# A change to a kernel

A Trainium2 kernel in raw Bass. Each change is traced through the code before it is run; then its result is given, and at the end why.

## The inputs

From the reference program:

~~~python
kernel_name = 'mk_prb_d2_jaxref_r8_79d5a0'
~~~

The reference program's inputs, by name, type and shape:

~~~text
L0_attn_hidden_states: float32 [1, 1024, 512]
L0_attn_Wq: float32 [512, 512]
L0_attn_Wkv: float32 [512, 32]
L0_attn_Wo: float32 [512, 512]
L0_ffn_qweight: int32 [8, 512, 16]
L0_ffn_lut4: float32 [512, 16]
L0_ffn_lut8: float32 [512, 256]
L0_ffn_bias: float32 [512]
L1_attn_wq: float32 [4096, 512]
L1_attn_wk: float32 [1024, 512]
L1_attn_wv: float32 [1024, 512]
L1_attn_wo: float32 [512, 4096]
L1_ffn_gate_w: float32 [1376, 512]
L1_ffn_up_w: float32 [1376, 512]
L1_ffn_down_w: float32 [512, 1376]
L1_ffn_gate_a: float32 [16, 512]
L1_ffn_gate_b: float32 [1376, 16]
L1_ffn_up_a: float32 [16, 512]
L1_ffn_up_b: float32 [1376, 16]
L1_ffn_down_a: float32 [16, 1376]
L1_ffn_down_b: float32 [512, 16]
~~~

## The kernel

This version passes the check below. Parts that the changes do not touch are left out, as marked.

~~~python
from contextlib import ExitStack
import concourse.bass as bass
from concourse import mybir
ALU = mybir.AluOpType
ACT = mybir.ActivationFunctionType
AX = mybir.AxisListType
F32 = mybir.dt.float32
F32R = mybir.dt.float32r
BF16 = mybir.dt.bfloat16
F16 = mybir.dt.float16
I32 = mybir.dt.int32
P = 128
S, D = 1024, 512
ST, DT, BLK = S // P, D // P, 512
NB = S // BLK
# ... lines 16 to 21 left out
QT = H0 * HD0 // P
NQ = QT * NB
QRING = 4
KPARTS = (0, 0, 1, 1, 2, 2, 0)
# ... lines 26 to 29 left out
H1, KV1, HD1 = 32, 8, 128
G1 = H1 // KV1
FH, RANK = 1376, 16
FT = -(-FH // P)
FLAST = FH - (FT - 1) * P
RS, RROWS = 32, 96
BEGIN = 2 * P
class Count:
    def __init__(self, sem):
        self.sem, self.n = sem, 0
    def inc(self, ins, by=1):
# ... lines 41 to 43 left out
def products(pe, out, left, right, first, last):
    (lh, ll), (rh, rl) = left, right
    pe.matmul(out, lh, rh, start=first, stop=False)
    pe.matmul(out, lh, rl, start=False, stop=False)
    return pe.matmul(out, ll, rh, start=False, stop=last)
# ... lines 49 to 54 left out
            "resid": sb("resid", [P, ST, D], F32),
            "xth": sb("xth", [P, DT, S], F32R),
            "xtl": sb("xtl", [P, DT, S], F32R),
# ... lines 58 to 72 left out
        def sem(n):
            return ctx.enter_context(nc.semaphore(name + n))
        self.x, self.xn, self.bank = keep["resid"], xn, bank
        self.xth, self.xtl, self.identf = keep["xth"], keep["xtl"], keep["identf"]
# ... lines 77 to 79 left out
        self.step = sem("norm_step")
        self.sd_ready = sem("sd_ready")
        self.xn_ready, self.turned = sem("xn_ready"), sem("turned")
        self.high_ready, self.low_ready = sem("high_ready"), sem("low_ready")
    def low(self, nc, dve, st):
        dve.wait_ge(self.turned, st + 1)
        dve.wait_ge(self.high_ready, st + 1)
        nc.vector.tensor_tensor(self.xtl[:, :, st * P:(st + 1) * P], self.bank(st).rearrange("p (c s) -> p c s", c=DT),
                                self.xth[:, :, st * P:(st + 1) * P].bitcast(F32), ALU.subtract).then_inc(self.low_ready, 1)
    def vector(self, nc, dve, arrived, meanwhile=lambda: None, lows=ST):
        step = Count(self.step)
# ... lines 91 to 135 left out
def interleave(main, side):
    out, at = [], 0
    for i, step in enumerate(main):
        out.append(step)
        want = (i + 1) * len(side) // len(main)
        out += side[at:want]
        at = want
    return out
def layer0(nc, a, keep):
    ctx = ExitStack()
    with ctx:
        def sb(name, shape, dt=F32):
            return ctx.enter_context(nc.sbuf_tensor(name, shape, dt))
        def sem(name):
            return ctx.enter_context(nc.semaphore(name))
        resid, xth, xtl = keep["resid"], keep["xth"], keep["xtl"]
        identf, identb, masku = keep["identf"], keep["identb"], keep["masku"]
        ps = ctx.enter_context(nc.psum_tensor("ps0", [P, 8, 512], F32))
        def bank(b):
            return ps[:, b % 8, :]
# ... lines 156 to 170 left out
        negm = sb("negm", [P, 2, H0])
# ... lines 172 to 190 left out
            def sbl(name, shape, dt=F32):
                return late.enter_context(nc.sbuf_tensor(name, shape, dt))
# ... lines 193 to 234 left out
        ACCB, TURNB = 6, 7
# ... lines 236 to 604 left out
        def _(dve):
# ... lines 606 to 750 left out
            def normalise(t, hg):
                u = hg + (HG0 * t - 1)
                dve.wait_ge(acc_turned, u + 1)
                src = ps[:, TURNB, 0:P].rearrange("p (h d) -> p h d", h=4)
# ... lines 755 to 770 left out
            def group(t, hg):
# ... lines 772 to 820 left out
            with dve.If(some > 0):
                step = Count(rare_step)
                dve.wait_ge(luth_in, 16)
                dve.wait_ge(x1_ready, ST)
                def chained(ins):
                    dve.wait_ge(rare_step, step.inc(ins))
# ... lines 827 to 837 left out
                base, per = step.n, 2 * DT + 1
# ... lines 839 to 900 left out
W_RING, RAW_RING = 3, 2
TILES = ST + 1
# ... lines 903 to 961 stand in the diff
        def sb(name, shape, dt=F32):
            return ctx.enter_context(nc.sbuf_tensor(name, shape, dt))
        def sem(name):
            return ctx.enter_context(nc.semaphore(name))
        resid, xth, xtl = keep["resid"], keep["xth"], keep["xtl"]
        identf, identb, masku = keep["identf"], keep["identb"], keep["masku"]
        ps = ctx.enter_context(nc.psum_tensor("ps1", [P, 8, 512], F32))
        def bank(b):
            return ps[:, b % 8, :]
        qth, qtl = sb("qth", [P, G1, S], F32R), sb("qtl", [P, G1, S], F32R)
        kth, ktl = sb("kth", [P, S], F32R), sb("ktl", [P, S], F32R)
        k0h, k0l = sb("k0h", [P, 2 * P], F32R), sb("k0l", [P, 2 * P], F32R)
# ... lines 974 to 979 left out
        cos, sin = (keep["raw"][:, 2 * i:2 * i + 2, :].rearrange("p b c -> p (b c)") for i in range(2))
        kscale, tscale = sb("kscale", [P, P]), sb("tscale", [P, P])
        negm, rowsum, rinv = sb("negm1", [P, NHEADS]), sb("rowsum", [P, NHEADS]), sb("rinv", [P, NHEADS])
        norm = Norm(nc, ctx, keep, "l1_", None, bank)
        with ExitStack() as early:
            norm.xn = early.enter_context(nc.sbuf_tensor("xn1", [P, ST, D], F32))
        with ExitStack() as late:
# ... lines 987 to 993 stand in the diff
        vth, vtl = (keep["rot"][:, 2 * NB * BLK:3 * NB * BLK].bitcast(F16)[:, i * S:(i + 1) * S] for i in range(2))
        const_in = sem("c1_in")
        raw_in = [sem(f"raw_in{i}") for i in range(RAW_RING)]
        w_split, w_high = sem("w_split"), sem("w_high")
# ... lines 998 to 1005 stand in the diff
        next_in = [sem(f"next_in{i}") for i in range(3)]
        cleared, waited = sem("cleared"), sem("waited")
        block = ctx.enter_context(nc.Block())
        first, more, final = first_steps(), group_steps(True), group_steps(False)
        CHUNKS = NCHUNK + G1
        def length(j):
            return PAIRS[j][0] + 1
        def head(n):
# ... lines 1014 to 1025 stand in the diff
            return ps[:, 2 * (n % 2):2 * (n % 2) + 2, :].rearrange("p b c -> p (b c)")
        def shift(t):
            return P if (t + 1) % (BLK // P) == 1 and t else 0
# ... lines 1029 to 1036 stand in the diff
                    step(s, g)
                    if late_step and i >= lag:
                        late_step(steps[i - lag], g)
                if late_step:
                    for s in steps[max(0, len(steps) - lag):]:
                        late_step(s, g)
            go(first, -1)
            with eng.Fori(0, KV1 - 1) as g:
# ... lines 1045 to 1054 stand in the diff
                r = k % RAW_RING
                src = a["w1"][g, c] if c < NCHUNK else a["wo1"][g, c - NCHUNK]
                sp.dma_start(raw[:, r, :], src).then_inc(raw_in[r], 16)
# ... lines 1058 to 1070 left out
            def turn_v(g):
                sp.wait_ge(vt_low, 2 * g + 2)
                sp.sem_inc(waited, 1)
                sp.wait_ge(av_unit, g * NUNIT + 1)
                sp.sem_inc(waited, 1)
# ... lines 1076 to 1105 stand in the diff
                    load_chunk(sp, a, keep["raw"], j, j, which, P, next_in[j])
            araw = keep["araw"]
# ... lines 1108 to 1113 left out
            for r in range(3):
                for which, name in enumerate(("gate", "up")):
                    sp.dma_start(keep["rot"][RS * r:RS * r + RANK, which * BEGIN:(which + 1) * BEGIN], a[name + "_b"][:, 0:BEGIN]).then_inc(next_in[2], 16)
            sp.wait_ge(next_in[0], 48)
            sp.wait_ge(next_in[1], 48)
            sp.wait_ge(next_in[2], 16 * 10)
# ... lines 1120 to 1125 stand in the diff
                    norm.tensor(nc, pe, range(EARLY, ST))
                    pe.wait_ge(norm.low_ready, ST)
                if f < 4:
                    if isinstance(g, int) and g == 0:
                        if f == 0:
# ... lines 1131 to 1147 stand in the diff
                j, i = divmod(n, 2)
                t, p = PAIRS[j]
                h = 2 * p + i
# ... lines 1151 to 1158 stand in the diff
                out = qk_banks(n)[:, shift(t):2 * BLK]
                cut = BLK - shift(t)
                for c0, c1 in ((0, min(cut, width)), (cut, width)):
# ... lines 1162 to 1166 left out
            def av(u, g):
                j, k = UNITS[u]
                t = PAIRS[j][0]
                if k == 0:
                    pe.wait_ge(o_low, g * NPAIR + max(1, j))
# ... lines 1172 to 1188 stand in the diff
            def step(s, g):
                kind, i = s
                if kind == "proj":
                    proj(i, g + 1)
                elif kind == "qk":
# ... lines 1194 to 1198 left out
                elif kind == "out":
                    out(i, g)
            pe.wait_ge(cleared, 2)
            walk(pe, step)
        @block.scalar
# ... lines 1204 to 1212 stand in the diff
                        act.wait_ge(v_turned, gg * 32)
                    for b in range(NB):
                        nc.scalar.activation(vth[:, b * BLK:(b + 1) * BLK], bank(2 + b), ACT.Copy, scale=vscale[:].bitcast(F32)).then_inc(vt_high, 1)
                elif kind == "av":
                    j, k = UNITS[i]
                    t, p = PAIRS[j]
                    if k + 2 > t:
# ... lines 1220 to 1223 left out
                        nc.scalar.activation(oth[:, ab, 2 * p:2 * p + 2, :], ps[:, 6 + j % 2, 0:2 * P].rearrange("p (h q) -> p h q", h=2),
                                             ACT.Copy, scale=vback[:, 1:2].bitcast(F32)).then_inc(o_high, 1)
            def late_step(s, g):
                kind, n = s
                if kind in ("qk", "qknext"):
# ... lines 1229 to 1239 stand in the diff
            dve.sem_inc(y_added, 1)
            dve.sem_inc(o_low, 1)
            dve.sem_inc(av_unit, 1)
            nc.vector.memset(k0h[:].bitcast(F32), 0.0).then_inc(cleared, 1)
            nc.vector.memset(k0l[:].bitcast(F32), 0.0).then_inc(cleared, 1)
# ... lines 1245 to 1248 left out
            def rope(f, g):
                gg = g + 1
                r = f if f < 2 else f - 2
                c = HD1 ** -0.5 if f >= 4 else 1.0
                dve.wait_ge(proj_filled, gg * NFILL + (f + 1))
# ... lines 1254 to 1266 stand in the diff
                nc.vector.tensor_reduce(vmax[:, b:b + 1], bank(2 + b), AX.X, ALU.max, apply_absolute_value=True).then_inc(v_step, 1)
            def power_of_two(gg):
                def chained(ins, n):
                    ins.then_inc(v_step, 1)
                    dve.wait_ge(v_step, gg * V_STEPS + n)
# ... lines 1272 to 1277 left out
            def low_v(b, gg):
                dve.wait_ge(vt_high, gg * 2 + (b + 1))
                cols = slice(b * BLK, (b + 1) * BLK)
                nc.vector.scalar_tensor_tensor(out=vtl[:, cols], in0=bank(2 + b), scalar=vscale[:].bitcast(F32), in1=vth[:, cols],
                                               op0=ALU.mult, op1=ALU.subtract).then_inc(vt_low, 1)
# ... lines 1283 to 1289 stand in the diff
                elif kind == "proj":
# ... lines 1291 to 1294 left out
                elif kind in ("qk", "qknext"):
                    gg = g + 1 if kind == "qknext" else g
                    if kind == "qknext" and i == 0:
                        nc.vector.tensor_copy(vback[:, 1:2], vback[:, 0:1]).then_inc(v_step, 1)
                    t = PAIRS[i // 2][0]
                    dve.wait_ge(qk_filled, gg * NHEADS + (i + 1))
                    if t:
# ... lines 1302 to 1315 stand in the diff
                    t, p = PAIRS[j]
                    if k + 2 > t:
                        dve.wait_ge(o_high, g * NPAIR + (j + 1))
                        ab = j % 2
                        nc.vector.scalar_tensor_tensor(out=otl[:, ab, 2 * p:2 * p + 2, :], in0=ps[:, 6 + j % 2, 0:2 * P].rearrange("p (h q) -> p h q", h=2),
                                                       scalar=vback[:, 1:2].bitcast(F32), in1=oth[:, ab, 2 * p:2 * p + 2, :].bitcast(F32),
                                                       op0=ALU.mult, op1=ALU.subtract).then_inc(o_low, 1)
                elif kind == "out":
# ... lines 1324 to 1332 stand in the diff
                    nc.vector.reciprocal(rinv[:, n - 1:n + 1], rowsum[:, n - 1:n + 1]).then_inc(rinv_ready, 1)
                    dve.wait_ge(rinv_ready, gg * NHEADS + n)
                    nc.vector.tensor_scalar(rinv[:, n - 1:n + 1], rinv[:, n - 1:n + 1], float(1 << P_SHIFT), None, ALU.mult).then_inc(rinv_ready, 1)
            walk(dve, step, 2, late_step)
        @block.gpsimd
        def _(pool):
            def split(src, high, low, n):
                pool.sem_inc(waited, 1)
# ... lines 1341 to 1367 stand in the diff
                if kind == "w":
                    pool.wait_ge(raw_in[i % RAW_RING], gg * (8 * CHUNKS) + 16 * (i // RAW_RING + 1))
                    if i >= W_RING:
                        pool.wait_ge(proj_filled, gg * NFILL + NB * (i - W_RING + 1))
                    else:
                        pool.wait_ge(proj_filled, gg * NFILL)
                    split(raw[:, i % RAW_RING, :], wh[:, i % W_RING, :], wl[:, i % W_RING, :], gg * CHUNKS + (i + 1))
                elif kind == "wo":
                    k = NCHUNK + i
                    pool.wait_ge(raw_in[k % RAW_RING], g * (8 * CHUNKS) + 16 * (k // RAW_RING + 1))
# ... lines 1378 to 1394 stand in the diff
                nc.gpsimd.memset(keep["rot"][0:RROWS, 0:2 * BEGIN], 0.0).then_inc(cleared, 1)
            pool.wait_ge(cleared, 3)
            walk(pool, step, 2, late_step, clear_low_rank)
def load_chunk(sp, a, raw, j, par, which, n, arrived):
    k = 3 * par + which
    if which < 2:
        name = "gate" if which == 0 else "up"
        src = a[name + "_last"] if n < P else a[name + "_main"][j]
        sp.dma_start(raw[:, k, 0:DT * n], src).then_inc(arrived, 16)
    else:
        src = a["down_main"][j] if n == P else a["down_last"]
# ... lines 1406 to 1408 left out
HSLOTS = 4
FOLD_IN_GATE_UP, FOLD_IN_DOWN = {2: 3, 3: 4, 5: 6, 7: 8, 9: 10}, {0: 2, 1: 5, 2: 7, 3: 9}
def gated(nc, a, keep):
    ctx = ExitStack()
    with ctx:
        def sb(name, shape, dt=F32):
            return ctx.enter_context(nc.sbuf_tensor(name, shape, dt))
        def sem(name):
            return ctx.enter_context(nc.semaphore(name))
        resid, xth, xtl = keep["resid"], keep["xth"], keep["xtl"]
        ps = ctx.enter_context(nc.psum_tensor("ps2", [P, 8, 512], F32))
        raw, low0 = keep["raw"], keep["rot"]
# ... lines 1421 to 1425 left out
        REST, FP = FH - BEGIN, FT * P
        LW = 2 * REST + D
        arep = sb("arep", [P, 2 * DT + FT, RROWS])
        sta = sb("sta", [RROWS, 2 * D + FP], F32R)
        stb = sb("stb", [RROWS, 2 * BEGIN], F32R)
        lraw, stc = sb("lraw", [RROWS, LW]), sb("stc", [RROWS, LW], F32R)
        raw_in = [sem(f"raw2_in{i}") for i in range(6)]
# ... lines 1433 to 1439 stand in the diff
        down_filled, added, out_done = sem("down_filled"), sem("added"), sem("out2_done")
        block = ctx.enter_context(nc.Block())
        GU_COLS, DB_COLS = slice(0, 2 * REST), slice(2 * REST, LW)
        A_TILES = ((4, 0, 4), (5, 4, 8), (4, 8, 12), (5, 12, 16), (4, 16, 19))
# ... lines 1444 to 1473 left out
        def _(sp):
# ... lines 1475 to 1478 left out
            for r in range(3):
                band = slice(RS * r, RS * r + RANK)
# ... lines 1481 to 1491 left out
        def _(pe):
            def turn_a(i):
                bank, c0, c1 = A_TILES[i]
# ... lines 1495 to 1501 left out
            def fold(j, which):
# ... lines 1503 to 1505 left out
                out, n = fold_bank(j, which), rows(j)
# ... lines 1507 to 1522 stand in the diff
                n, par = rows(j), j % 2
                for b in range(NB):
# ... lines 1525 to 1549 left out
            def down(i, members):
# ... lines 1551 to 1554 left out
                for t in range(ST):
# ... lines 1556 to 1559 left out
                    for j in members:
                        n, slot = rows(j), j % HSLOTS
# ... lines 1562 to 1589 left out
        def _(act):
            nc.scalar.activation(*spread(0, 2 * DT), ACT.Copy).then_inc(gu_spread, 1)
            def high_a(i):
                bank, c0, c1 = A_TILES[i]
# ... lines 1594 to 1597 left out
            def high(j, which):
                f = 3 * j + which
                act.wait_ge(fold_added, f + 1)
                part_free(act, j, which)
                nc.scalar.activation(part_tile(HIGH, j, which), raw_tile(j, which), ACT.Copy).then_inc(w_high, 1)
# ... lines 1603 to 1609 left out
            def hidden(j):
                n = rows(j)
                for b in range(NB):
                    act.wait_ge(hid_made, 2 * j + (b + 1))
                    slot_free(act, j)
                    nc.scalar.activation(hidh[0:n, j % HSLOTS, b * BLK:(b + 1) * BLK], hid[0:n, b, :], ACT.Copy).then_inc(hid_high, 1)
            high(0, 0)
            high(0, 1)
# ... lines 1618 to 1624 stand in the diff
            hidden(0)
            high_a(4)
            high(1, 2)
# ... lines 1628 to 1631 left out
            for i in range(len(DOWN)):
# ... lines 1633 to 1636 left out
                if i in FOLD_IN_DOWN:
                    high(FOLD_IN_DOWN[i], 2)
                if i == 0:
                    high_tile(3)
# ... lines 1641 to 1649 stand in the diff
                part = sta[RS:2 * RS, c0 * P:c1 * P]
                nc.vector.tensor_tensor(part, ps[RS:2 * RS, bank, 0:(c1 - c0) * P], part.bitcast(F32), ALU.subtract).then_inc(a_low, 1)
            nc.vector.memset(lraw[:, DB_COLS], 0.0).then_inc(l_zero, 1)
            split_a(0)
            split_a(1)
            def add(j, which):
# ... lines 1656 to 1660 left out
            def hidden(j):
                n = rows(j)
                for b in range(NB):
# ... lines 1664 to 1668 left out
                    nc.vector.tensor_tensor(hid[0:n, b, :], ps[0:n, 2 * b + 1, :], sg[0:n, b, :], ALU.mult).then_inc(hid_made, 1)
            add(0, 0)
# ... lines 1671 to 1679 stand in the diff
                add(j, which)
# ... lines 1681 to 1688 stand in the diff
                        add(j, which)
# ... lines 1690 to 1703 left out
        def _(pool):
            def low(j, which):
                f = 3 * j + which
                pool.wait_ge(w_high, f + 1)
                part_free(pool, j, which)
                nc.gpsimd.tensor_tensor(part_tile(LOW, j, which), raw_tile(j, which), part_tile(HIGH, j, which).bitcast(F32), ALU.subtract).then_inc(w_split, 1)
            def hidden(j):
                n, slot = rows(j), j % HSLOTS
                for b in range(NB):
# ... lines 1713 to 1715 left out
                    cols = slice(b * BLK, (b + 1) * BLK)
# ... lines 1717 to 1736 left out
def _constants():
# ... lines 1738 to 1767 left out
    cos, sin = np.cos(angle).astype(np.float32), np.sin(angle).astype(np.float32)
# ... lines 1769 to 1771 left out
    kscale = np.tile(key_scale[None, :], (P, 1))
    tscale = np.where(pos[:, None] >= 35 + 72, key_scale[None, :], 1.0).astype(np.float32)
# ... lines 1774 to 1809 left out
~~~

## The check

Each version is built for the chip and then run in the instruction-level simulator with its race detector on. The run must end, and the outputs must be finite and agree with the reference within bounds. A version can fail by a data race, a semaphore race, a deadlock, NaN or inf, wrong values, a read of memory that it has not written, or a refusal by the build. The simulator fills memory that was never written with NaN and refuses most reads of bytes that still belong to an earlier tile.

## Change 1, to the kernel above

~~~diff
--- before.py
+++ after.py
@@ -903,59 +903,56 @@
 AHEAD, SPLIT_AHEAD = 4, 2
 NPAIR, NUNIT, NHEADS = len(PAIRS), len(UNITS), 2 * len(PAIRS)
 NCHUNK, NFILL = 2 + G1, NB * (2 + G1)
-ROT_STEPS = 4 + 9
 NTOK = len(PAIRS) // 2
 CARRIED = 2 * AHEAD
 P_SHIFT, V_SHIFT = 15, 12
 V_STEPS = 8
+TAIL = NPAIR - AHEAD
 def group_steps(more):
     main = [[] for _ in PAIRS]
     for u, (j, k) in enumerate(UNITS):
         main[j].append(("av", u))
-    out = [("wo", i) for i in range(G1)]
-    for j in range(NPAIR):
-        side = []
-        if j + AHEAD < NPAIR:
-            side += [("qk", 2 * (j + AHEAD)), ("qk", 2 * (j + AHEAD) + 1)]
+    steps = []
+    for j in range(TAIL):
+        side = [("split", j + SPLIT_AHEAD), ("qk", 2 * (j + AHEAD)), ("qk", 2 * (j + AHEAD) + 1)]
         q, r = divmod(j, 4)
         if r == 0 and q:
-            side.insert(0, ("out", 2 * q - 2))
-            side.insert(2, ("out", 2 * q - 1))
-        if j + SPLIT_AHEAD < NPAIR:
-            side.insert(0, ("split", j + SPLIT_AHEAD))
-        if more and 4 <= j < 4 + W_RING:
-            side.append(("w", j - 4))
-        if more and j >= NPAIR - 2:
-            half = NFILL // 2
-            for f in range((j - NPAIR + 2) * half, (j - NPAIR + 3) * half):
-                side.append(("proj", f))
-                if f % NB == NB - 1 and f // NB + W_RING < NCHUNK:
-                    side.append(("w", f // NB + W_RING))
-        out += interleave(main[j], side)
-    outs = [("out", NTOK - 2), ("out", NTOK - 1)]
-    return out + (change(outs) if more else outs)
-def change(outs=()):
-    nxt = [("qknext", n) for n in range(CARRIED)]
-    splits = [("splitnext", j) for j in range(SPLIT_AHEAD)]
-    outs = [[o] for o in outs] or [[], []]
-    return [("vturn", 0), *nxt[0:2], *outs[0], *nxt[2:4], *outs[1], nxt[4], splits[0], *nxt[5:8], splits[1]]
+            side.insert(1, ("out", 2 * q - 2))
+            side.insert(3, ("out", 2 * q - 1))
+        if j < G1:
+            side.append(("wo", j))
+        if more and G1 <= j < G1 + W_RING:
+            side.append(("w", j - G1))
+        steps += interleave(main[j], side)
+    a, b, c, d = main[TAIL:]
+    first_out, last_out = ("out", NTOK - 4), ("out", NTOK - 2)
+    second_out, final_out = ("out", NTOK - 3), ("out", NTOK - 1)
+    if not more:
+        steps += [("split", TAIL + 2), first_out, *a, ("split", TAIL + 3), second_out, *b, *c, *d]
+        return steps + [last_out, final_out]
+    steps += [("split", TAIL + 2), first_out, a[0], ("proj", 0), a[1], ("proj", 1), ("w", 3), *a[2:]]
+    steps += [("split", TAIL + 3), second_out, b[0], ("proj", 2), *b[1:], ("proj", 3), ("w", 4)]
+    steps += [*c, ("proj", 4), d[0], ("proj", 5), ("w", 5), *d[1:], ("proj", 6), ("proj", 7)]
+    return steps + change(last_out, final_out)
+def change(*outs):
+    score = [("qknext", n) for n in range(CARRIED)]
+    last_out, final_out = ([outs[0]], [outs[1]]) if outs else ([], [])
+    return [("vturn", 0), *last_out, score[0], ("proj", 8), ("proj", 9), score[1], ("proj", 10), score[2], ("proj", 11), score[3],
+            ("splitnext", 0), *final_out, score[4], score[5], ("splitnext", 1), score[6], score[7]]
 def first_steps():
-    out = [("w", c) for c in range(W_RING)]
-    for f in range(NFILL):
-        out.append(("proj", f))
-        if f % NB == NB - 1 and f // NB + W_RING < NCHUNK:
-            out.append(("w", f // NB + W_RING))
-    return out + change()
+    return [*(("w", c) for c in range(W_RING)), ("proj", 0), ("proj", 1), ("w", 3), ("proj", 2), ("proj", 3), ("w", 4),
+            ("proj", 4), ("proj", 5), ("w", 5), ("proj", 6), ("proj", 7), *change()]
+RING = [s for s in group_steps(True) if s[0] == "out" or (s[0] == "proj" and s[1] >= 4)]
 FIRST_TILE = [n for n in range(NHEADS) if PAIRS[n // 2][0] == 0]
 LAST_UNIT = {j: u for u, (j, _) in enumerate(UNITS)}
 def place(j):
     t, pair = PAIRS[j][0], j % 2
     first = PAIRS[j - 1][0] + 1 if pair else 0
     return 2 * P * first, 2 * P * (first + t + 1)
-def overlapped(j, ring):
+def overlapped(j):
     lo, hi = place(j)
-    before = range(max(0, j - 2 * ring - 1), j - 2 * ring + 2)
-    return [i for i in before if i < j and i // 2 == j // 2 - ring and place(i)[0] < hi and lo < place(i)[1]]
+    slot = 2 * ((j // 2 - 2) % (NPAIR // 2))
+    return [i for i in (slot, slot + 1) if place(i)[0] < hi and lo < place(i)[1]]
 def layer1(nc, a, keep):
     ctx = ExitStack()
     with ctx:
@@ -987,7 +984,8 @@
             def sbl(name, shape, dt=F32):
                 return late.enter_context(nc.sbuf_tensor(name, shape, dt))
             pexp = sbl("pexp", [P, 2, 2 * TILES * P])
-            ph, pl = sbl("ph", [P, 2 * TILES * P], F16), sbl("pl", [P, 2 * TILES * P], F16)
+            ph = sbl("ph", [P, 2, 2 * TILES * P], F16)
+            pl = pexp.bitcast(F16)
             pth, ptl = sbl("pth", [P, 2, 2 * TILES * P], F16), sbl("ptl", [P, 2, 2 * TILES * P], F16)
             oth, otl = sbl("oth", [P, 2, G1, P], F32R), sbl("otl", [P, 2, G1, P], F32R)
         rota, rotb = (keep["rot"][:, i * NB * BLK:(i + 1) * NB * BLK].rearrange("p (b c) -> p b c", b=NB) for i in range(2))
@@ -998,8 +996,8 @@
         proj_filled, rope_read = sem("proj_filled"), sem("rope_read")
         v_step, vt_high, vt_low, v_turned = (sem(n) for n in ("v_step", "vt_high", "vt_low", "v_turned"))
         rotated_ready, rot_step, kq_ready = sem("rotated_ready"), sem("rot_step"), sem("kq_ready")
-        qk_filled, max_step, max_ready, exp_ready, rinv_ready = (
-            sem(n) for n in ("qk_filled", "max_step", "max_ready", "exp_ready", "rinv_ready"))
+        swapped, turned_half, rot_high = sem("swapped"), sem("turned_half"), sem("rot_high")
+        qk_filled, max_ready, exp_ready, rinv_ready = (sem(n) for n in ("qk_filled", "max_ready", "exp_ready", "rinv_ready"))
         ph_ready, pl_ready, av_unit, out_filled = sem("ph_ready"), sem("pl_ready"), sem("av_unit"), sem("out_filled")
         p_turned = [sem(f"p_turned{i}") for i in range(4)]
         o_high, o_low, y_added = sem("o_high"), sem("o_low"), sem("y_added")
@@ -1014,12 +1012,17 @@
             j, i = divmod(n, 2)
             lo, hi = place(j)
             return slice(lo + i * (hi - lo) // 2, lo + (i + 1) * (hi - lo) // 2)
-        def pbuf(n):
-            return pexp[:, n // 4 % 2, head(n)]
-        def pair(j):
-            return slice(*place(j))
-        def turned(part, j):
-            return part[:, j // 2 % 2, pair(j)]
+        def of_head(part, n):
+            return part[:, n // 4 % 2, head(n)]
+        def of_pair(part, j):
+            return part[:, j // 2 % 2, slice(*place(j))]
+        def low_of_pair(j):
+            lo, hi = place(j)
+            return pl[:, j // 2 % 2, 2 * lo:lo + hi]
+        def low_of_head(n):
+            j, i = divmod(n, 2)
+            width = length(j) * P
+            return low_of_pair(j)[:, i * width:(i + 1) * width]
         def p_turns(j):
             return p_turned[j % 4]
         def qk_banks(n):
@@ -1029,8 +1032,13 @@
         def scores_of(n):
             t = PAIRS[n // 2][0]
             return qk_banks(n)[:, shift(t):shift(t) + (t + 1) * P]
-        def out_bank(o):
-            return 4 + o % 2
+        def ring_bank(kind, i):
+            return 4 + RING.index((kind, i)) % 2
+        def proj_bank(f):
+            return bank(f) if f < 4 else bank(ring_bank("proj", f))
+        def maxima_before(n):
+            return sum(m < n for m in FIRST_TILE)
+        NMAX = NHEADS + len(FIRST_TILE)
         def walk(eng, step, lag=0, late_step=None, before_last=lambda: None):
             def go(steps, g):
                 for i, s in enumerate(steps):
@@ -1045,10 +1053,17 @@
                 go(more, g)
             before_last()
             go(final, KV1 - 1)
+        def rotated_part(k_part, q_part, f):
+            cols = slice(f % NB * BLK, (f % NB + 1) * BLK)
+            return k_part[:, cols] if f < 2 else q_part[:, (f - 4) // NB, cols]
         def free_probabilities(eng, n, g):
-            before = overlapped(n // 2, 2)
-            if before:
-                eng.wait_ge(pl_ready, g * NHEADS + (2 * before[-1] + 2))
+            j = n // 2
+            if j >= 4:
+                for i in overlapped(j):
+                    eng.wait_ge(p_turns(i), g * (32 * (NPAIR // 4)) + 32 * (i // 4 + 1))
+            elif not isinstance(g, int):
+                for i in overlapped(j):
+                    eng.wait_ge(p_turns(i), g * (32 * (NPAIR // 4)))
         @block.sync
         def _(sp):
             def load(c, g, k):
@@ -1076,30 +1091,34 @@
                 sp.dma_start_transpose(vh[:], vth).then_inc(v_turned, 16)
                 sp.dma_start_transpose(vl[:], vtl).then_inc(v_turned, 16)
             def turn_pair(j, g):
-                before = overlapped(j, 2)
-                if before:
-                    sp.wait_ge(av_unit, g * NUNIT + (LAST_UNIT[before[-1]] + 2))
-                    sp.sem_inc(waited, 1)
+                if j >= 4:
+                    sp.wait_ge(av_unit, g * NUNIT + (LAST_UNIT[overlapped(j)[-1]] + 2))
+                else:
+                    sp.wait_ge(av_unit, g * NUNIT + 1)
+                sp.sem_inc(waited, 1)
                 sp.wait_ge(ph_ready, g * NHEADS + (2 * j + 2))
                 sp.sem_inc(waited, 1)
-                sp.dma_start_transpose(turned(pth, j).rearrange("p (c q) -> p c q", q=P), ph[:, pair(j)]).then_inc(p_turns(j), 16)
+                sp.dma_start_transpose(of_pair(pth, j).rearrange("p (c q) -> p c q", q=P), of_pair(ph, j)).then_inc(p_turns(j), 16)
                 sp.wait_ge(pl_ready, g * NHEADS + (2 * j + 2))
                 sp.sem_inc(waited, 1)
-                sp.dma_start_transpose(turned(ptl, j).rearrange("p (c q) -> p c q", q=P), pl[:, pair(j)]).then_inc(p_turns(j), 16)
+                sp.dma_start_transpose(of_pair(ptl, j).rearrange("p (c q) -> p c q", q=P), low_of_pair(j)).then_inc(p_turns(j), 16)
             def step(s, g):
+                kind, i = s
+                if kind == "vturn":
+                    turn_v(g + 1)
+                elif kind == "split":
+                    turn_pair(i, g)
+                elif kind == "splitnext":
+                    turn_pair(i, g + 1)
+            def late_step(s, g):
                 kind, i = s
                 if kind == "w":
                     load_behind(i, g + 1)
                 elif kind == "wo":
                     load_behind(NCHUNK + i, g)
-                elif kind == "vturn":
-                    turn_v(g + 1)
-                elif kind == "split":
-                    turn_pair(i, g)
-                elif kind == "splitnext":
-                    turn_pair(i, g + 1)
-            walk(sp, step)
+            walk(sp, step, 6, late_step)
             sp.wait_ge(rope_read, KV1 * 10)
+            sp.wait_ge(turned_half, KV1 * 10)
             sp.wait_ge(w_split, KV1 * CHUNKS)
             for j in range(2):
                 for which in range(3):
@@ -1120,6 +1139,19 @@
         @block.tensor
         def _(pe):
             norm.tensor(nc, pe, range(EARLY))
+            def ring_free(kind, i, g):
+                at = RING.index((kind, i))
+                was, k = RING[at - 2]
+                if at < 2 or was == kind:
+                    group = g
+                else:
+                    group = g if kind == "out" else g - 1
+                if was == "out":
+                    if not isinstance(g, int) or kind == "out":
+                        pe.wait_ge(y_added, group * NTOK + (k + 2))
+                else:
+                    pe.wait_ge(rope_read, group * 10 + (k - 1))
+                    pe.wait_ge(swapped, group * 10 + (k - 1))
             def proj(f, g):
                 c, b = divmod(f, NB)
                 if isinstance(g, int) and g == 0 and f == 1:
@@ -1131,17 +1163,13 @@
                             pe.wait_ge(norm.low_ready, ST // NB)
                     else:
                         pe.wait_ge(exp_ready, g * NHEADS)
-                elif f < 6:
-                    pe.wait_ge(rope_read, g * 10 + (f - 3))
-                elif f < 8:
-                    pe.wait_ge(vt_low, g * 2 + (f - 5))
                 else:
-                    pe.wait_ge(rope_read, g * 10 + (f - 5))
+                    ring_free("proj", f, g)
                 if b == 0:
                     pe.wait_ge(w_split, g * CHUNKS + (c + 1))
                 for d in range(DT):
                     w = (wh[:, c % W_RING, d * P:(d + 1) * P], wl[:, c % W_RING, d * P:(d + 1) * P])
-                    last = products(pe, bank(f % 4), w, (xth[:, d, b * BLK:(b + 1) * BLK], xtl[:, d, b * BLK:(b + 1) * BLK]),
+                    last = products(pe, proj_bank(f), w, (xth[:, d, b * BLK:(b + 1) * BLK], xtl[:, d, b * BLK:(b + 1) * BLK]),
                                     d == 0, d == DT - 1)
                 last.then_inc(proj_filled, 1)
             def qk(n, g):
@@ -1151,8 +1179,11 @@
                 if n >= 2:
                     pe.wait_ge(exp_ready, g * NHEADS + (n - 1))
                 else:
-                    pe.wait_ge(rope_read, g * 10 + (8 + 2 * n))
-                    pe.wait_ge(vt_low, g * 2 + 2)
+                    if n == 0:
+                        pe.wait_ge(rope_read, g * 10 + 2)
+                        pe.wait_ge(swapped, g * 10 + 2)
+                    else:
+                        pe.wait_ge(vt_low, g * 2 + 2)
                 pe.wait_ge(kq_ready, g * 10 + (2 * h + 4))
                 q = (qth[:, h, t * P:(t + 1) * P], qtl[:, h, t * P:(t + 1) * P])
                 width = (t + 1) * P
@@ -1172,17 +1203,17 @@
                     pe.wait_ge(p_turns(j), g * (32 * (NPAIR // 4)) + 32 * (j // 4 + 1))
                 if u == 0:
                     pe.wait_ge(v_turned, 32 * g + 32)
-                high, low = (turned(part, j).rearrange("p (i k q) -> p k i q", i=2, q=P) for part in (pth, ptl))
+                high, low = (of_pair(part, j).rearrange("p (i k q) -> p k i q", i=2, q=P) for part in (pth, ptl))
                 for kk in range(k, min(k + 2, t + 1)):
                     last = products(pe, ps[:, 6 + j % 2, 0:2 * P].rearrange("p (i q) -> p i q", i=2), (vh[:, kk, :], vl[:, kk, :]),
                                     (high[:, kk, :, :], low[:, kk, :, :]), kk == 0, kk == t)
                 last.then_inc(av_unit, 1)
             def out(o, g):
                 q, ab = divmod(o, 2)
-                pe.wait_ge(y_added, g * NTOK + max(1, o))
+                ring_free("out", o, g)
                 pe.wait_ge(o_low, g * NPAIR + (4 * q + 4 + ab))
                 pe.wait_ge(w_split, g * CHUNKS + CHUNKS)
-                b = out_bank(o)
+                b = ring_bank("out", o)
                 for h in range(G1):
                     last = products(pe, bank(b), (oth[:, ab, h, :], otl[:, ab, h, :]), (woh[:, h, :], wol[:, h, :]), h == 0, h == G1 - 1)
                 last.then_inc(out_filled, 1)
@@ -1204,9 +1235,27 @@
         def _(act):
             norm.scalar_sqrt(nc, act, False)
             norm.scalar_high(nc, act)
+            def swap(f, gg):
+                r = f if f < 2 else f - 2
+                act.wait_ge(proj_filled, gg * NFILL + (f + 1))
+                if r >= 2 or not isinstance(gg, int):
+                    act.wait_ge(kq_ready, gg * 10 + (r - 1))
+                c = HD1 ** -0.5 if f >= 4 else 1.0
+                src = proj_bank(f)
+                nc.scalar.activation(rotb[0:64, r % 2, :], src[64:128, :], ACT.Copy, scale=c)
+                nc.scalar.activation(rotb[64:128, r % 2, :], src[0:64, :], ACT.Copy, scale=c).then_inc(swapped, 1)
+            def high(f, gg):
+                r = f if f < 2 else f - 2
+                act.wait_ge(rotated_ready, gg * 10 + (r + 1))
+                act.wait_ge(qk_filled, gg * NHEADS)
+                if r == 0:
+                    act.wait_ge(rot_step, gg * 3 + 3)
+                nc.scalar.activation(rotated_part(kth, qth, f), rota[:, r % 2, :], ACT.Copy).then_inc(rot_high, 1)
             def step(s, g):
                 kind, i = s
-                if kind == "proj" and i == 4:
+                if kind == "proj" and i not in (2, 3):
+                    swap(i, g + 1)
+                elif kind == "proj" and i == 3:
                     gg = g + 1
                     act.wait_ge(v_step, gg * V_STEPS + V_STEPS - 1)
                     if not isinstance(gg, int):
@@ -1229,11 +1278,13 @@
                     gg = g + 1 if kind == "qknext" else g
                     j, i = divmod(n, 2)
                     t = PAIRS[j][0]
-                    act.wait_ge(max_ready, gg * NHEADS + (n + 1))
-                    src = scores_of(n) if t else pbuf(n)
+                    act.wait_ge(max_ready, gg * NMAX + (n + 1 + maxima_before(n + 1)))
+                    src = scores_of(n) if t else of_head(pexp, n)
                     if t:
                         free_probabilities(act, n, gg)
-                    nc.scalar.activation(pbuf(n), src, ACT.Exp, bias=negm[:, n:n + 1], accum_out=rowsum[:, n:n + 1]).then_inc(exp_ready, 1)
+                    nc.scalar.activation(of_head(pexp, n), src, ACT.Exp, bias=negm[:, n:n + 1], accum_out=rowsum[:, n:n + 1]).then_inc(exp_ready, 1)
+                elif kind == "proj" and n not in (2, 3):
+                    high(n, g + 1)
             walk(act, step, 2, late_step)
         @block.vector
         def _(dve):
@@ -1254,13 +1305,12 @@
                 if r >= 2 or not isinstance(gg, int):
                     dve.wait_ge(kq_ready, gg * 10 + (r - 1))
                 cols = slice(f % NB * BLK, (f % NB + 1) * BLK)
-                src = bank(f % 4)
-                nc.vector.scalar_tensor_tensor(out=rota[:, r % 2, :], in0=src, scalar=c, in1=cos[:, cols], op0=ALU.mult, op1=ALU.mult)
-                nc.vector.scalar_tensor_tensor(out=rotb[0:64, r % 2, :], in0=src[64:128, :], scalar=c, in1=sin[64:128, cols],
-                                               op0=ALU.mult, op1=ALU.mult)
-                nc.vector.scalar_tensor_tensor(out=rotb[64:128, r % 2, :], in0=src[0:64, :], scalar=c, in1=sin[0:64, cols],
+                nc.vector.scalar_tensor_tensor(out=rota[:, r % 2, :], in0=proj_bank(f), scalar=c, in1=cos[:, cols],
                                                op0=ALU.mult, op1=ALU.mult).then_inc(rope_read, 1)
+            def add_halves(f, gg):
+                r = f if f < 2 else f - 2
                 dve.wait_ge(rope_read, gg * 10 + (r + 1))
+                dve.wait_ge(turned_half, gg * 10 + (r + 1))
                 nc.vector.tensor_tensor(rota[:, r % 2, :], rota[:, r % 2, :], rotb[:, r % 2, :], ALU.add).then_inc(rotated_ready, 1)
             def largest(b, gg):
                 dve.wait_ge(proj_filled, gg * NFILL + (3 + b))
@@ -1283,7 +1333,7 @@
             def step(s, g):
                 kind, i = s
                 if kind == "proj" and i not in (2, 3):
-                    if i == 5:
+                    if i == 4:
                         low_v(0, g + 1)
                         low_v(1, g + 1)
                     rope(i, g)
@@ -1302,14 +1352,14 @@
                         nc.vector.tensor_reduce(negm[:, i:i + 1], scores_of(i), AX.X, ALU.max, negate=True).then_inc(max_ready, 1)
                     else:
                         free_probabilities(dve, i, gg)
-                        nc.vector.tensor_tensor(pbuf(i), scores_of(i), tscale[:], ALU.mult).then_inc(max_step, 1)
-                        dve.wait_ge(max_step, gg * 4 + FIRST_TILE.index(i) + 1)
-                        nc.vector.tensor_reduce(negm[:, i:i + 1], pbuf(i), AX.X, ALU.max, negate=True).then_inc(max_ready, 1)
+                        nc.vector.tensor_tensor(of_head(pexp, i), scores_of(i), tscale[:], ALU.mult).then_inc(max_ready, 1)
+                        dve.wait_ge(max_ready, gg * NMAX + (i + 1 + maxima_before(i)))
+                        nc.vector.tensor_reduce(negm[:, i:i + 1], of_head(pexp, i), AX.X, ALU.max, negate=True).then_inc(max_ready, 1)
                 elif kind in ("split", "splitnext"):
                     gg = g + 1 if kind == "splitnext" else g
                     for n in (2 * i, 2 * i + 1):
                         dve.wait_ge(ph_ready, gg * NHEADS + (n + 1))
-                        nc.vector.scalar_tensor_tensor(out=pl[:, head(n)], in0=pbuf(n), scalar=rinv[:, n:n + 1], in1=ph[:, head(n)],
+                        nc.vector.scalar_tensor_tensor(out=low_of_head(n), in0=of_head(pexp, n), scalar=rinv[:, n:n + 1], in1=of_head(ph, n),
                                                        op0=ALU.mult, op1=ALU.subtract).then_inc(pl_ready, 1)
                 elif kind == "av":
                     j, k = UNITS[i]
@@ -1324,9 +1374,11 @@
                     t = QUADS[i // 2][i % 2]
                     dve.wait_ge(out_filled, g * NTOK + (i + 1))
                     dve.wait_ge(y_added, g * NTOK + 1)
-                    nc.vector.tensor_tensor(resid[:, t, :], ps[:, out_bank(i), :], resid[:, t, :], ALU.add).then_inc(y_added, 1)
+                    nc.vector.tensor_tensor(resid[:, t, :], bank(ring_bank("out", i)), resid[:, t, :], ALU.add).then_inc(y_added, 1)
             def late_step(s, g):
                 kind, n = s
+                if kind == "proj" and n not in (2, 3):
+                    add_halves(n, g + 1)
                 if kind in ("qk", "qknext") and n % 2 == 1:
                     gg = g + 1 if kind == "qknext" else g
                     dve.wait_ge(exp_ready, gg * NHEADS + (n + 1))
@@ -1341,27 +1393,32 @@
                 nc.gpsimd.tensor_scalar(high, src, 1.0, 1.0, ALU.mult, ALU.mult).then_inc(w_high, 1)
                 pool.wait_ge(w_high, n)
                 nc.gpsimd.tensor_tensor(low, src, high.bitcast(F32), ALU.subtract).then_inc(w_split, 1)
-            def rotated(f, gg):
+            def half(f, gg):
                 r = f if f < 2 else f - 2
-                base = 0 if r == 0 else 4 + (r - 1)
                 if r == 0:
                     pool.wait_ge(const_in, 64)
-                pool.wait_ge(rotated_ready, gg * 10 + (r + 1))
+                pool.wait_ge(swapped, gg * 10 + (r + 1))
+                pool.sem_inc(waited, 1)
+                cols = slice(f % NB * BLK, (f % NB + 1) * BLK)
+                nc.gpsimd.tensor_tensor(rotb[:, r % 2, :], rotb[:, r % 2, :], sin[:, cols], ALU.mult).then_inc(turned_half, 1)
+            def first_keys(gg):
+                sums = rota[:, 0, 0:P]
+                pool.wait_ge(rotated_ready, gg * 10 + 1)
                 pool.wait_ge(qk_filled, gg * NHEADS)
-                sums = rota[:, r % 2, :]
-                def chained(ins, n):
-                    ins.then_inc(rot_step, 1)
-                    pool.wait_ge(rot_step, gg * ROT_STEPS + (base + n))
-                cols = slice(f % NB * BLK, (f % NB + 1) * BLK)
+                pool.sem_inc(waited, 1)
+                nc.gpsimd.tensor_scalar(k0h[:, 0:P], sums, 1.0, 1.0, ALU.mult, ALU.mult).then_inc(rot_step, 1)
+                pool.wait_ge(rot_step, gg * 3 + 1)
+                nc.gpsimd.tensor_tensor(k0l[:, 0:P], sums, k0h[:, 0:P].bitcast(F32), ALU.subtract).then_inc(rot_step, 1)
+                pool.wait_ge(rot_step, gg * 3 + 2)
+                nc.gpsimd.tensor_tensor(sums, sums, kscale[:], ALU.mult).then_inc(rot_step, 1)
+            def low(f, gg):
+                r = f if f < 2 else f - 2
                 if r == 0:
-                    pool.sem_inc(waited, 1)
-                    chained(nc.gpsimd.tensor_scalar(k0h[:, 0:P], sums[:, 0:P], 1.0, 1.0, ALU.mult, ALU.mult), 1)
-                    chained(nc.gpsimd.tensor_tensor(k0l[:, 0:P], sums[:, 0:P], k0h[:, 0:P].bitcast(F32), ALU.subtract), 2)
-                    chained(nc.gpsimd.tensor_tensor(sums[:, 0:P], sums[:, 0:P], kscale[:], ALU.mult), 3)
-                high, low = (kth[:, cols], ktl[:, cols]) if r < 2 else (qth[:, (r - 2) // NB, cols], qtl[:, (r - 2) // NB, cols])
+                    first_keys(gg)
+                pool.wait_ge(rot_high, gg * 10 + (r + 1))
                 pool.sem_inc(waited, 1)
-                chained(nc.gpsimd.tensor_scalar(high, sums, 1.0, 1.0, ALU.mult, ALU.mult), 4 if r == 0 else 1)
-                nc.gpsimd.tensor_tensor(low, sums, high.bitcast(F32), ALU.subtract).then_inc(kq_ready, 1)
+                nc.gpsimd.tensor_tensor(rotated_part(ktl, qtl, f), rota[:, r % 2, :], rotated_part(kth, qth, f).bitcast(F32),
+                                        ALU.subtract).then_inc(kq_ready, 1)
             def step(s, g):
                 kind, i = s
                 gg = g + 1
@@ -1378,17 +1435,17 @@
                     pool.wait_ge(y_added, g * NTOK + 1)
                     split(raw[:, k % RAW_RING, :], woh[:, i, :], wol[:, i, :], g * CHUNKS + (k + 1))
                 elif kind == "proj" and i not in (2, 3):
-                    rotated(i, gg)
+                    half(i, gg)
             def late_step(s, g):
                 kind, n = s
                 if kind in ("qk", "qknext") and n % 2 == 1:
                     gg = g + 1 if kind == "qknext" else g
-                    for j in overlapped(n // 2, 1):
-                        pool.wait_ge(p_turns(j), gg * (32 * (NPAIR // 4)) + 32 * (j // 4 + 1))
                     pool.wait_ge(rinv_ready, gg * NHEADS + (n + 1))
                     pool.sem_inc(waited, 1)
-                    nc.gpsimd.tensor_scalar(ph[:, head(n - 1)], pbuf(n - 1), rinv[:, n - 1:n], 1.0, ALU.mult, ALU.mult).then_inc(ph_ready, 1)
-                    nc.gpsimd.tensor_scalar(ph[:, head(n)], pbuf(n), rinv[:, n:n + 1], 1.0, ALU.mult, ALU.mult).then_inc(ph_ready, 1)
+                    for m in (n - 1, n):
+                        nc.gpsimd.tensor_scalar(of_head(ph, m), of_head(pexp, m), rinv[:, m:m + 1], 1.0, ALU.mult, ALU.mult).then_inc(ph_ready, 1)
+                elif kind == "proj" and n not in (2, 3):
+                    low(n, g + 1)
             def clear_low_rank():
                 pool.wait_ge(rotated_ready, KV1 * 10)
                 pool.wait_ge(kq_ready, KV1 * 10)
@@ -1433,7 +1490,7 @@
         l_zero, l_in = sem("l_zero"), [sem(f"l_in{i}") for i in range(2)]
         gu_spread, down_spread = sem("gu_spread"), sem("down_spread")
         a_turned, a_high, a_low = sem("a_turned"), sem("a_high"), sem("a_low")
-        b_high, b_low, db_high, db_low, gu_high, gu_low = (sem(n) for n in ("b_high", "b_low", "db_high", "db_low", "gu_high", "gu_low"))
+        b_parts, db_parts, gu_parts = (sem(n) for n in ("b_parts", "db_parts", "gu_parts"))
         fold_filled, fold_added = sem("fold_filled"), sem("fold_added")
         w_high, w_split = sem("w2_high"), sem("w2_split")
         gu_filled, silu_done, hid_made, hid_high, hid_low = (sem(n) for n in ("gu_filled", "silu_done", "hid_made", "hid_high", "hid_low"))
@@ -1507,16 +1564,16 @@
                 if which < 2:
                     pe.wait_ge(a_low, which + 1)
                     if j < 2:
-                        pe.wait_ge(b_low, 1)
+                        pe.wait_ge(b_parts, 2)
                         b = stb[:, which * BEGIN + j * P:which * BEGIN + j * P + n]
                     else:
-                        pe.wait_ge(gu_low, 1)
+                        pe.wait_ge(gu_parts, 2)
                         b = stc[:, which * REST + (j - 2) * P:which * REST + (j - 2) * P + n]
                     for c in range(DT):
                         last = pe.matmul(out[:, c * n:(c + 1) * n], sta[:, which * D + c * P:which * D + (c + 1) * P], b, start=True, stop=True)
                 else:
                     pe.wait_ge(a_low, 2 + j // 4 + 1)
-                    pe.wait_ge(db_low, 1)
+                    pe.wait_ge(db_parts, 2)
                     last = pe.matmul(out, sta[:, 2 * D + j * P:2 * D + j * P + n], stc[:, DB_COLS], start=True, stop=True)
                 last.then_inc(fold_filled, 1)
             def gate_up(j, between=()):
@@ -1618,7 +1675,7 @@
             high_a(2)
             high_a(3)
             act.wait_ge(l_in[1], 16 * 6)
-            nc.scalar.activation(stc[:, GU_COLS], lraw[:, GU_COLS], ACT.Copy).then_inc(gu_high, 1)
+            nc.scalar.activation(stc[:, GU_COLS], lraw[:, GU_COLS], ACT.Copy).then_inc(gu_parts, 1)
             silu(0)
             for j, which in ((0, 2), (1, 0), (1, 1)):
                 high(j, which)
@@ -1641,9 +1698,9 @@
         @block.vector
         def _(dve):
             band = slice(2 * RS, RROWS)
-            nc.vector.tensor_copy(stb[:], low0[0:RROWS, 0:2 * BEGIN]).then_inc(b_high, 1)
-            dve.wait_ge(b_high, 1)
-            nc.vector.tensor_tensor(stb[band, :], low0[band, 0:2 * BEGIN], stb[band, :].bitcast(F32), ALU.subtract).then_inc(b_low, 1)
+            nc.vector.tensor_copy(stb[:], low0[0:RROWS, 0:2 * BEGIN]).then_inc(b_parts, 1)
+            dve.wait_ge(b_parts, 1)
+            nc.vector.tensor_tensor(stb[band, :], low0[band, 0:2 * BEGIN], stb[band, :].bitcast(F32), ALU.subtract).then_inc(b_parts, 1)
             def split_a(i):
                 bank, c0, c1 = A_TILES[i]
                 dve.wait_ge(a_high, i + 1)
@@ -1671,9 +1728,9 @@
             add(0, 1)
             nc.vector.memset(lraw[:, GU_COLS], 0.0).then_inc(l_zero, 1)
             dve.wait_ge(l_in[0], 16 * 3)
-            nc.vector.tensor_copy(stc[:, DB_COLS], lraw[:, DB_COLS]).then_inc(db_high, 1)
-            dve.wait_ge(db_high, 1)
-            nc.vector.tensor_tensor(stc[band, DB_COLS], lraw[band, DB_COLS], stc[band, DB_COLS].bitcast(F32), ALU.subtract).then_inc(db_low, 1)
+            nc.vector.tensor_copy(stc[:, DB_COLS], lraw[:, DB_COLS]).then_inc(db_parts, 1)
+            dve.wait_ge(db_parts, 1)
+            nc.vector.tensor_tensor(stc[band, DB_COLS], lraw[band, DB_COLS], stc[band, DB_COLS].bitcast(F32), ALU.subtract).then_inc(db_parts, 1)
             split_a(2)
             split_a(3)
             for j, which in ((0, 2), (1, 0), (1, 1)):
@@ -1681,8 +1738,8 @@
             hidden(0)
             split_a(4)
             add(1, 2)
-            dve.wait_ge(gu_high, 1)
-            nc.vector.tensor_tensor(stc[band, GU_COLS], lraw[band, GU_COLS], stc[band, GU_COLS].bitcast(F32), ALU.subtract).then_inc(gu_low, 1)
+            dve.wait_ge(gu_parts, 1)
+            nc.vector.tensor_tensor(stc[band, GU_COLS], lraw[band, GU_COLS], stc[band, GU_COLS].bitcast(F32), ALU.subtract).then_inc(gu_parts, 1)
             def add_tile(j):
                 if j < FT:
                     for which in range(2):
~~~

### Trace

1. Hunks in order.
- Step lists: `group_steps`, `change` and `first_steps` are rewritten. `RING`, `TAIL` and the one-argument `overlapped` are new, and `ROT_STEPS` goes.
- Buffers: `ph` gets two slots, and `pl` becomes `pexp.bitcast(F16)`.
- Semaphores: `swapped`, `turned_half` and `rot_high` are new; `max_step` goes.
- Helpers: `of_head`, `of_pair`, `low_of_pair`, `ring_bank`, `proj_bank`, `NMAX` and `free_probabilities`, which now waits on `p_turned`.
- SP: loads move to a late step of lag 6; `turn_pair` has new waits.
- PE: `ring_free` guards banks 4 and 5 for `out` and for `proj` 4 to 11; the waits of `qk` 0 and 1 change.
- ACT: `swap` and `high` are added. DVE: `rope` is cut, `add_halves` is added, and `low_v` moves to i == 4. Pool: `half`, `first_keys` and `low`.
- `gated`: pairs of semaphores are merged into `b_parts`, `db_parts` and `gu_parts`.

2. Sizes. G1 = 4 and ST = 8 give 16 entries in `PAIRS` (8 tiles by 2 head pairs), so NPAIR = 16, NHEADS = 32, NTOK = 8 and TAIL = 12. Space: `ph` grows by 2*9*128*2 = 4608 bytes and the separate `pl` of 4608 bytes goes, so the net is zero.

3. Does the low half in `pexp` destroy live data? For width w elements per head, head 0's low part occupies bytes 4lo to 4lo+2w, and head 1's occupies 4lo+2w to 4lo+4w. Both lie inside head 0's fp32 block. Within head 0, the fp16 write at 2k trails the fp32 read at 4k. Head 1's write comes after head 0's op on the same in-order DVE queue, and Pool's read of head 0 is covered by `dve.wait_ge(ph_ready, gg * NHEADS + (n + 1))`. Head 1's fp32 block is untouched.

4. When is a `pexp` slot rewritten? For j = 4, slot = 2*((2-2)%8) = 0, so pairs 0 and perhaps 1 are awaited at g*128 + 32. For j = 0 of a later group, slot = 12 and the full g*128 is awaited. In the first pass gg is the int 0 and nothing has been turned yet. The transpose that reads `pl` is therefore complete before the exponentials overwrite it. `turn_pair` for j >= 4 also waits for the AV of an overlapping predecessor, so the two sets of increments on one `p_turned` semaphore do not mix.

5. SP lag 6. In `first_steps` the indices are w0, w1, w2 = 0, 1, 2, w3 = 5, w4 = 8, w5 = 11 and vturn = 14. Before vturn, late steps have run to index 7, so w0 to w3 have had their late loads. vturn needs `vt_low` and `av_unit` >= 1, which `dve.sem_inc(av_unit, 1)` gives. The body of `load_behind` is left out, and the printed calls show no cycle here.

6. The ring order, from `group_steps(True)`. At j = 4 the side list starts as [split 6, qk 16, qk 17]. `insert(1, out 0)` and `insert(3, out 1)` make it [split 6, out 0, qk 16, out 1, qk 17, w 0]. At j = 8 come out 2 and out 3. The tail gives out 4, out 5, proj 4 to 7, and `change` gives out 6, proj 8 to 11, out 7. RING is therefore o0, o1, o2, o3, o4, o5, p4, p5, p6, p7, o6, p8, p9, p10, p11, o7: 16 entries, banks 4 and 5 alternating.

7. `ring_free` for out 0 at g: at = 0, and `RING[-2]` is proj 11. group = g, so the waits are rope_read >= g*10+10 and swapped >= g*10+10. Those are this group's own projections, made one walk earlier, and both counts are reachable.

8. `ring_free` for out 1 at g: at = 1, and `RING[at - 2]` is `RING[-1]`, which is ("out", 7). `at < 2` sets group = g. The line `if not isinstance(g, int) or kind == "out"` is true, so PE executes `pe.wait_ge(y_added, group * NTOK + (k + 2))`, which is y_added >= 8g + 9. Can that count be reached? The semaphore starts at 1 through `dve.sem_inc(y_added, 1)` and gains one per `out` step on DVE. In the first loop trip g = 0, and before out 1 only out 0 has been added, so the value is 2.

9. Is there another producer? The printed increments of `y_added` are that first one and the residual add. The add for out 1 needs out_filled >= 2, which PE gives after its blocked wait. PE must pass out 1 before it can issue outs 2 to 7, which are what would bring the count to 9. The previous group's out 7 corresponds to 8g + 1, so the threshold is eight too high. The removed wait was `g * NTOK + max(1, o)`, which for out 1 is 8g + 1 and is already met at that point. The cycle does not depend on timing.

10. Can something avoid this step? `first` holds no outs. `more` runs at g = 0 inside `Fori`, and its out 1 is reached at j = 4 on every schedule.

11. Other ring entries. out 2 waits 8g + 2 for out 0, which is right. proj 4 (gg = g+1) follows out 4 and waits 8g + 6, also right. proj 8 waits rope_read for proj 7. proj 9 in the first pass skips the out wait, but proj 8 has already waited for count 6, covering proj 6 in bank 4. out 6 follows proj 6 of the next group, yet waits only rope_read >= 10g + 5 where 10(g+1) + 5 would be the matching count. Its bank reuse is unprotected, a possible race later in the walk.

12. PSUM readers. `swap` on ACT and `rope` on DVE both wait for the same `proj_filled`, then read the same bank. The Trainium skill's PSUM page states that ScalarE and VectorE reads of one bank and quadrant collide even as read against read. Nothing orders these two. Whether the detector counts two reads is not shown by the printed lines, so this stays a rival that would occur earlier.

13. Sign of the rotation. The old code made `rotb[0:64]` from `src[64:128]` times `sin[64:128]`; Pool now uses the sin rows of the destination, 0 to 63. `_constants` is unchanged and its sin layout is left out. Since the halves are only added, a sign must sit in those rows, and values would probably be wrong. That would show only if the run ended.

14. `gated` merges: `b_parts` goes 1 then 2, with the second op issued behind a wait for 1 and PE waiting for 2. `db_parts` is the same. `gu_parts` takes 1 from ACT, then 2 from DVE behind `dve.wait_ge(gu_parts, 1)`. All are ordered.

15. Weighing. The wait of out 1 for 8g + 9 at a value of 8g + 2 is certain in the first loop trip, before out 6's weak guard matters and before any output is compared. The read-against-read bank overlap is earlier but only counts if reads are checked against each other. The forecast is a hang: PE waits on `y_added` while DVE waits on `out_filled`.

Verdict before the run: it deadlocks (chance of passing: 3 in 100).

### Result

The version failed with a data race.

~~~text
PsumBankConflict: PSUM bank conflict (core 0): DVE READ(ps1) and the earlier Activation READ(ps1) both use PSUM bank 0, partitions 0-31, and nothing orders them: the earlier instruction is Activation instruction #395 and engine DVE is only synchronized with Activation instructions through #393.
Prior Instruction I-9315 : ACT Activation out=[dt.float32@rot_set+197632:[[3072, 64], [1, 512]]] in=[dt.float32@ps1_set:[[4096, 64], [1, 512]], 0, 1, 0] func=ActivationFunctionType.Copy  update:S[swapped]++1
Current Instruction I-10055 : DVE TensorScalarPtr wait:S[proj_filled]>=1 out=[dt.float32@rot_set:[[3072, 128], [1, 512]]] in=[dt.float32@ps1_set:[[4096, 128], [1, 512]], 1, dt.float32@raw2_set:[[3072, 128], [1, 512]]] op0=AluOpType.mult reverse0=False op1=AluOpType.mult reverse1=False apply_transpose=False is_tensor_scalar_addr=False is_scalar_tensor_tensor=True is_tensor_tensor_scan=False negate_second_output=False  update:S[rope_read]++1
~~~

## Trying a fix

Steps 12, 8, 11 and 13 found these. ACT #395, the second copy of `swap(0)`, and DVE's first `rope`, released by `proj_filled` >= 1, read bank 0 unordered; `rope` needs `swapped`. Likewise mended: the 8g+9 wait, guards of `out` 6/7 including the final walk, likely sine signs.

~~~diff
--- before.py
+++ after.py
@@ -1143,12 +1143,9 @@
                 at = RING.index((kind, i))
                 was, k = RING[at - 2]
-                if at < 2 or was == kind:
-                    group = g
-                else:
-                    group = g if kind == "out" else g - 1
                 if was == "out":
-                    if not isinstance(g, int) or kind == "out":
-                        pe.wait_ge(y_added, group * NTOK + (k + 2))
-                else:
+                    if kind == "proj" and not isinstance(g, int):
+                        pe.wait_ge(y_added, (g - 1) * NTOK + (k + 2))
+                elif kind == "proj" or at < 2 or not isinstance(g, int):
+                    group = g + 1 if kind == "out" and at >= 2 else g
                     pe.wait_ge(rope_read, group * 10 + (k - 1))
                     pe.wait_ge(swapped, group * 10 + (k - 1))
@@ -1211,4 +1208,5 @@
             def out(o, g):
                 q, ab = divmod(o, 2)
+                pe.wait_ge(y_added, g * NTOK + max(1, o))
                 ring_free("out", o, g)
                 pe.wait_ge(o_low, g * NPAIR + (4 * q + 4 + ab))
@@ -1241,5 +1239,5 @@
                 if r >= 2 or not isinstance(gg, int):
                     act.wait_ge(kq_ready, gg * 10 + (r - 1))
-                c = HD1 ** -0.5 if f >= 4 else 1.0
+                c = -(HD1 ** -0.5) if f >= 4 else -1.0
                 src = proj_bank(f)
                 nc.scalar.activation(rotb[0:64, r % 2, :], src[64:128, :], ACT.Copy, scale=c)
@@ -1306,4 +1304,5 @@
                     dve.wait_ge(kq_ready, gg * 10 + (r - 1))
                 cols = slice(f % NB * BLK, (f % NB + 1) * BLK)
+                dve.wait_ge(swapped, gg * 10 + (r + 1))
                 nc.vector.scalar_tensor_tensor(out=rota[:, r % 2, :], in0=proj_bank(f), scalar=c, in1=cos[:, cols],
                                                op0=ALU.mult, op1=ALU.mult).then_inc(rope_read, 1)
~~~

Each DVE read of a projection bank now follows both ACT copies, and `swap` needs only earlier steps, so no cycle arises. `out` 1 waits for 8g+1, and `out` 6 and 7 wait for the next group's counts 5 and 9, skipped in the final walk. No space is added. The negated ACT scale assumes that the two halves of the left-out sine table are negatives of each other; that and the unseen loader with lag 6 are the main risks. Chance of passing: 66 in 100.

The patched version failed with a data race.

~~~text
RaceCondition: Single-core race (core 0)
WRITE(pexp) without proper synchronization with prior op READ(pexp) which is DVE instruction #558, but this WRITE is only synchronized with DVE instructions through #556.
Prior Instruction I-10155 : DVE TensorScalarPtr wait:S[ph_ready]>=1 out=[dt.float16@pexp_set:[[9216, 128], [1, 1024]]] in=[dt.float32@pexp_set:[[4608, 128], [1, 1024]], dt.float32@rinv_set:[[32, 128], [1, 1]], dt.float16@ph_set:[[4608, 128], [1, 1024]]] op0=AluOpType.mult reverse0=False op1=AluOpType.subtract reverse1=False apply_transpose=False is_tensor_scalar_addr=False is_scalar_tensor_tensor=True is_tensor_tensor_scan=False negate_second_output=False  update:S[pl_ready]++1
[cut]
~~~

### A second try, on top of the first

The first fault is gone: the simulator now reaches the first low halves, where a fault that it hid shows. The message names the prior READ(pexp), DVE #558, `ph_ready` >= 1: head 0 of a 1024-wide pair, fp32 bytes 0 to 4095 per partition. The writer is cut away. The next printed writer of those bytes is the same DVE loop for head 1: `low_of_head(1)` starts at fp16 element 1024 and covers bytes 2048 to 4095. It waits only for `ph_ready` >= 2, which likely reaches back to the `rinv` work. Queue order, on which step 3 relied, does not count as completion here. The change's `pl = pexp.bitcast(F16)` set this off. The odd head must wait until `pl_ready` counts the even head. A later exponential already waits through `p_turned`, so it needs nothing.

~~~diff
--- before.py
+++ after.py
@@ -1359,4 +1359,6 @@
                     for n in (2 * i, 2 * i + 1):
                         dve.wait_ge(ph_ready, gg * NHEADS + (n + 1))
+                        if n % 2:
+                            dve.wait_ge(pl_ready, gg * NHEADS + n)
                         nc.vector.scalar_tensor_tensor(out=low_of_head(n), in0=of_head(pexp, n), scalar=rinv[:, n:n + 1], in1=of_head(ph, n),
                                                        op0=ALU.mult, op1=ALU.subtract).then_inc(pl_ready, 1)
~~~

Before odd head n, exactly n low halves of the group have been issued and each adds one to `pl_ready`, so gg*32 + n is always reached and head 0's read is complete before its bytes are written. No space is added. What remains is what this race hid: the loop trips with the ring and `p_turned` counts, the lagged loads behind left-out lines, and the assumed antisymmetry of the sine table, seen only when outputs are compared. Chance of passing: 66 in 100.

The patched version passed the check.

The run shows that the two patches together are enough for the check; the result was not run on a chip. The last patch orders the odd head's write after the even head's read. The second message has its writer cut away, so that this writer was head 1's low half is inferred from the code and from the pass. In the second try, "a 1024-wide pair" should read a pair whose heads are 1024 wide: the pair spans 2048 elements. The `swapped` waits in `ring_free` and `qk` are now redundant. "Each DVE read of a projection bank" is too wide: `largest` and `low_v` read banks without a `swap`. The ring guards and the sign, guessed from a left-out table, were not run alone.

## Why change 1 failed

Two engines may not use one PSUM bank and quadrant together, reads against reads included. The rule comes from the message and from the Trainium skill's PSUM page. In the kernel before the change all three reads of a roped projection were on DVE, so no second engine read its bank alongside them.

The second rule, as the check applies it to DVE here: an instruction that writes bytes which an earlier one on the same engine reads must be ordered after that one's completion. No run shows whether a chip would be harmed by this second fault. A separate `pl` kept those bytes apart before the change.

A chip would be harmed by the first fault: the skill reports `PSUM_COLLISION` (status 1004) for overlapping ScalarE and VectorE reads, with mostly wrong data in the readers.

The trace in hindsight. Step 12 found the pair, then left it a rival: "Whether the detector counts two reads is not shown". The PSUM rule it cited, and the check's own race detector, should have decided. Step 15 then ranked a hang in the first loop trip above an unordered pair at the very first projection.

The hang of steps 8 to 10 is sound on recount: out 1 waits for 8g + 9 at a value of 8g + 2. No run met it, and the patched version waits for 8g + 1. Step 11's stale guard is also real by the code; the patched version waits with `group = g + 1`, and it was not run alone. Step 13's sign suspicion is likely right: the halves are only added before and after, so the sign must sit in the sin rows, and Pool takes the other half's rows. The patched version negates the scale to match; no run tested the sign alone.

Step 3 closed head 1's overwrite of head 0's fp32 block by queue order, which is issue order. The quoted `ph_ready` wait orders Pool's reads, not DVE's. The second message names head 0's read as the earlier side, and with the DVE wait on `pl_ready` between the two heads the check passed.

To carry over. When a change moves part of a PSUM read to a second engine and both use one bank and quadrant, check that one reader is ordered after the other's completion, not just after the producer. When it lays one buffer over another, check the same for two instructions of one engine. Then rank the faults by where each is first met.
